# A change to a kernel

A Trainium2 kernel in raw Bass. Each change is traced through the code before it is run; then its result is given, and at the end why.

## The inputs

The reference program's inputs, by name, type and shape:

~~~text
x: float32 [8, 256, 128]
ctx_1024: float32 [8, 1601, 128]
itok_BxSx64_0_2047: int32 [8, 256, 64]
L0_xattn_Wq: float32 [128, 128]
L0_xattn_bq: float32 [128]
L0_xattn_Wkv: float32 [128, 256]
L0_xattn_bkv: float32 [256]
L0_xattn_Wo: float32 [128, 128]
L0_xattn_bo: float32 [128]
L0_ffn_w1: float32 [8, 352, 128]
L0_ffn_w2: float32 [8, 128, 352]
L0_ffn_w3: float32 [8, 352, 128]
L0_ffn_new_w1: float32 [1, 352, 128]
L0_ffn_new_w2: float32 [1, 128, 352]
L0_ffn_new_w3: float32 [1, 352, 128]
L0_ffn_gate_weight: float32 [8, 128]
L0_ffn_new_gate_weight: float32 [1, 128]
L0_ffn_gate_bias: float32 [1]
L1_xattn_W_q: float32 [128, 128]
L1_xattn_W_kv_down: float32 [128, 128]
L1_xattn_W_kv_up: float32 [256, 128]
L1_xattn_W_out: float32 [128, 128]
L1_ffn_gate_w: float32 [8, 128]
L1_ffn_w_gate: float32 [8, 128, 176]
L1_ffn_w_up: float32 [8, 128, 176]
L1_ffn_w_down: float32 [8, 176, 128]
L1_ffn_sw_gate: float32 [128, 176]
L1_ffn_sw_up: float32 [128, 176]
L1_ffn_sw_down: float32 [176, 128]
L1_ffn_shared_gate_w: float32 [1, 128]
~~~

## The kernel

This version passes the check below. Parts that the changes do not touch are left out, as marked.

~~~python
import numpy as np
import concourse.bass as bass
from concourse import mybir
from contextlib import ExitStack
P = 128
NB, NQ, D = 8, 256, 128
NS = NQ // P
NK = 1601
NK1 = 256
NIDX = 64
H, HD = 16, 8
NP = H // 2
SLOT = 64
KC = (NK + P - 1) // P
KLAST = NK - (KC - 1) * P
KC1 = NK1 // P
V1 = HD + 1
QPART = (0, 1, 2, 0, 1, 0)
KPART = (0, 0, 0, 1, 1, 2)
NT = len(QPART)
KROWS = NT * HD
MROWS = KROWS + 3
SCALE = float(HD) ** -0.5
EPS = 1e-5
NE = 9
# ... lines 26 to 28 left out
NEG = -1e30
CWP = 32
CWR = 2 * CWP + NE
NPS = 6
NHV = 6
QD = 32
TWO_ONES = float(np.array([1.0, 1.0], np.float32).view(np.uint16)[1::2].copy().view(np.float32)[0])
NM = 4
KM = (NK + NM - 1) // NM
MMAX = 512
def rows(c, total):
    return min(P, total - c * P)
def build(nc, x, ctx_in, itok, Wq, bq, Wkv, bkv, Wo, bo, w1, w2, w3, nw1, nw2, nw3, gw, ngw, gb,
          Wq1, Wd1, Wu1, Wout1, gw1, wg, wu, wd, swg, swu, swd, sgw, out):
    f32, bf16, i32, u32 = mybir.dt.float32, mybir.dt.bfloat16, mybir.dt.int32, mybir.dt.uint32
    ALU, ACT, AX = mybir.AluOpType, mybir.ActivationFunctionType, mybir.AxisListType.X
    k_parts = nc.dram_tensor("k_parts", [3, P, NK], bf16, kind="Internal").ap()
    k1_parts = nc.dram_tensor("k1_parts", [3, P, NK1], bf16, kind="Internal").ap()
    with ExitStack() as es:
        def sb(name, shape, dt=f32):
            return es.enter_context(nc.sbuf_tensor(name, shape, dt))
        def psum(name, width):
            return es.enter_context(nc.psum_tensor(name, [P, width], f32))
# ... lines 52 to 61 left out
        sel = [sb("sel0", [CWR, F0], bf16), sb("sel1", [CWR, F1], bf16)]
        sq_nat = sb("sq_nat", [P, 5, P])
        ident, identb = sb("ident", [P, P]), sb("identb", [P, P], bf16)
        iota_i, iota_f, iotab = sb("iota_i", [P, P], i32), sb("iota_f", [P, P]), sb("iotab", [P, P], bf16)
        comb = sb("comb", [P, 2 * V1])
# ... lines 67 to 73 left out
        kf, kres = big[:, 0:NK], big[:, 1602:1602 + NK]
        kpart = [big[:, 3204 + 802 * t:3204 + 802 * (t + 1)].bitcast(bf16)[:, 0:NK] for t in range(3)]
        w1_nat = big[:, 0:NC0 * P].rearrange("p (c d) -> p c d", d=P)
        w3_nat = big[:, 4096:4096 + NC0 * P].rearrange("p (c d) -> p c d", d=P)
        kst = sb("kst", [P, NP, NK + 1], bf16)
        w2_nat = kst[:, :, :].rearrange("p a k -> p (a k)").bitcast(f32)[:, 0:F0]
        k1st = sb("k1st", [P, NP, NK1], bf16)
        vaug, v1aug = sb("vaug", [P, KC, H, V1]), sb("v1aug", [P, KC1, H, V1])
        ctx_sb, ctxT = sb("ctx_sb", [P, KC, D]), sb("ctxT", [P, NK])
        cT = sb("cT", [P, NK1])
        kpart1 = [sb(f"kpart1_{t}", [P, NK1], bf16)[:, :] for t in range(3)]
        qs, qres = sb("qs", [P, NS, H, HD]), sb("qres", [P, NS, H, HD])
        qst = sb("qst", [P, NS, H, SLOT], bf16)
        qa = sb("qa", [P, NP, NS, P], bf16)
        qb = sb("qb", [P, 2, 2, NQ], bf16)
        mx = sb("mx", [P, 2, NS, 2, NM])
        mx1 = sb("mx1", [P, NP, 2, NS])
        nm, nmr = sb("nm", [P, 2, NS, 2]), sb("nmr", [P, NS, 2])
        probs = sb("probs", [P, NPS, 512])
        kf1, kres1 = probs[:, 2, 0:NK1], probs[:, 2, NK1:2 * NK1]
        oT = sb("oT", [P, NQ])
        raw = sb("raw", [P, NS, H, V1])
        att, attT = sb("att", [P, NS, H, HD]), sb("attT", [P, NQ])
        rec = sb("rec", [P, NS, H])
        idx_i, idx_f = sb("idx_i", [P, NS, NIDX], i32), sb("idx_f", [P, NS, NIDX])
        idx_t, idx_hi, idx_lo = (sb(n, [P, P]) for n in ("idx_t", "idx_hi", "idx_lo"))
        idx_c = sb("idx_c", [P, P, 2], bf16)
        cntT = sb("cntT", [P, KC1, NQ])
        maskT, maskq = sb("maskT", [P, KC1, NQ], bf16), sb("maskq", [P, NS, NK1], bf16)
        lz, le, ls = sb("lz", [P, NS, NE]), sb("le", [P, NS, NE]), sb("ls", [P, NS, NE])
        lneg, lsum, lrec = sb("lneg", [P, NS]), sb("lsum", [P, NS]), sb("lrec", [P, NS])
# ... lines 105 to 110 left out
        th, gt, hu = (big[:, 5632 + 768 * k:5632 + 768 * (k + 1)].rearrange("p (n q) -> p n q", q=NQ) for k in range(3))
        hid = probs[:, 0:2, :].rearrange("p a (b q) -> p (a b) q", b=2)
        a0, a1 = psum("a0", 1024), psum("a1", 1024)
        bs = [psum(f"b{k}", 512) for k in range(3)]
        ob = psum("ob", 512)
        quarter = [a0[:, 0:512], a0[:, 512:1024], a1[:, 0:512], a1[:, 512:1024]]
        gu_bank = quarter[0:3]
        cb_bank = bs[0:2]
        cnt_bank = [bs[1], ob]
        side_bank = [bs[2][:, :], quarter[3]]
        bsb = [b[:, :].bitcast(bf16) for b in bs]
        all_bank = [(bs[2][:, :].bitcast(bf16), quarter[3].bitcast(bf16)), (bsb[0], bsb[1])]
        norm_bank, q_bank = [quarter[3], quarter[0]], [bs[2][:, :], quarter[2]]
        first_sem = [None]
        def sem(name):
            s = es.enter_context(nc.semaphore(name))
            if first_sem[0] is None:
                first_sem[0] = s.num
            last_sem[0] = s.num
            return s
# ... lines 131 to 134 left out
        q_psum, qst_ready, all_psum, all_read = (sem(n) for n in ("q_psum", "qst_ready", "all_psum", "all_read"))
# ... lines 136 to 138 left out
        pair_ready, pair_read, m1_ready = sem("pair_ready"), sem("pair_read"), sem("m1_ready")
        b1_ready, b1_read, pv1_done, oT1_ready = (sem(n) for n in ("b1_ready", "b1_read", "pv1_done", "oT1_ready"))
# ... lines 141 to 158 left out
        def meet(eng, k):
            eng.drain().then_inc(met, 1)
            eng.wait_ge(go[k], 1)
            eng.sem_clear(go[k])
        class Steps:
            def __init__(self, eng, s):
                self.eng, self.s, self.n = eng, s, 0
            def do(self, ins):
                self.n += 1
                ins.then_inc(self.s, 1)
            def wait(self):
                self.eng.wait_ge(self.s, self.n)
            def link(self, ins):
                self.do(ins)
                self.wait()
# ... lines 174 to 190 left out
        def _(sp):
            def load_x(b):
                sp.dma_start(xs[0][:, :, :], x[b].rearrange("a (s p) d -> p (a s) d", p=P)).then_inc(x_in, 16)
                sp.dma_start(idx_i[:, :, :], itok[b].rearrange("a (s p) k -> p (a s) k", p=P)).then_inc(idx_in, 16)
            def load_ctx(b):
                sp.dma_start(ctx_sb[:, 0:KC - 1, :],
                             ctx_in[b, 0:(KC - 1) * P, :].rearrange("a (c p) d -> p (a c) d", p=P)).then_inc(ctx_in_s, 16)
                sp.dma_start(ctx_sb[0:KLAST, KC - 1, :],
                             ctx_in[b, (KC - 1) * P:NK, :].rearrange("a k d -> (a k) d")).then_inc(ctx_in_s, 16)
            def spread(parts, scratch, dst, done, filled, ready):
                for t in range(3):
# ... lines 202 to 205 left out
                    for hh in range(2):
                        for term in range(NT):
                            if KPART[term] == t:
                                r = SLOT * hh + HD * term
                                sp.dma_start(dst[r:r + HD, :, 0:src.shape[3]], src[hh]).then_inc(filled, 16)
            sp.dma_start(w1_nat[:, 0:22, :], w1.rearrange("e i d -> (e i) d").rearrange("(c p) d -> p c d", p=P)).then_inc(w_in, 16)
            sp.dma_start(w1_nat[:, 22:24, :], nw1[0, 0:256, :].rearrange("(c p) d -> p c d", p=P)).then_inc(w_in, 16)
# ... lines 213 to 217 left out
            sp.dma_start(w2_nat[:, 8 * I0:F0], nw2[0]).then_inc(w_in, 16)
            sp.dma_start(sq_nat[:, 0, :], Wq1).then_inc(w_in, 16)
            sp.dma_start(sq_nat[:, 1, :], Wd1).then_inc(w_in, 16)
            sp.dma_start(sq_nat[:, 2:4, :], Wu1.rearrange("(c p) d -> p c d", p=P)).then_inc(w_in, 16)
            sp.dma_start(sq_nat[:, 4, :], Wout1).then_inc(w_in, 16)
            for k, (a, b) in enumerate(((gw, ngw), (gw1, sgw))):
                sp.dma_start(gT_nat[k][0:8, :], a).then_inc(w_in, 16)
# ... lines 225 to 260 left out
            with sp.Fori(0, NB) as i:
# ... lines 262 to 272 left out
                sp.wait_ge(att_done, 2)
                spread(kpart1, k1_parts, k1st, kw1_done, k1st_in, kp1_ready)
                sp.wait_ge(x_ready, 4)
                sp.dma_start(out[bass.ds(i, 1)].rearrange("a (s p) d -> p (a s) d", p=P), xs[4][:, :, :]).then_inc(out_stored, 16)
                close()
            sp.wait_ge(out_stored, 16)
        NH0 = NP * NS * NM
        PARTS = NS * NM
        NG = (KC + 1) // 2
        NX, NX1 = NP * KC, NP * KC1
        Q_AT, O_AT, C_AT = KC - 3, 1, 5
        CTX = 2
        START, LEAD, LAG = 10, 12, 3
        fills0 = [("q", 0)]
        for x in range(NX):
            p, c = divmod(x, KC)
            fills0.append(("e", x))
            if c == C_AT and p >= 1:
                fills0.append(("c", p - 1))
            if c == Q_AT and p + 1 < NP:
                fills0.append(("q", p + 1))
        fills0.append(("c", NP - 1))
        fills1 = [("q", 0)]
        for p in range(NP):
            fills1 += [("e", 2 * p), ("e", 2 * p + 1)]
            if p + 1 < NP:
                fills1.append(("q", p + 1))
            if p >= 2:
                fills1.append(("c", p - 2))
        fills1 += [("c", NP - 2), ("c", NP - 1)]
        COUNT = (20, 36, 96, 108)
        fill0, fill1 = ({f: n for n, f in enumerate(fills)} for fills in (fills0, fills1))
        def group(x):
            return NG * (x // KC) + x % KC // 2
        def pair_rows(x):
            return probs[:, x % NPS, :].rearrange("p (h q) -> p h q", h=2)
        @block.tensor
        def _(pe):
            def keep_clock(n):
                for _ in range(n):
                    pe.matmul(quarter[1], identb[:, :], identb[:, :].unsqueeze(1).to_broadcast([P, 4, P]), start=True, stop=True)
            def norm_T(n, last):
                pe.wait_ge(ln_ready, n)
                for s in range(NS):
                    m = pe.transpose(norm_bank[not last][:, s * P:(s + 1) * P], xn[:, s, :], ident[:, :])
                m.then_inc(xT_psum, 1)
            def project(n, src, w, last):
                pe.wait_ge(xT_ready, n)
                for s in range(NS):
                    m = pe.matmul(q_bank[not last][:, s * P:(s + 1) * P], src[:, s * P:(s + 1) * P], w, start=True, stop=True)
                m.then_inc(q_psum, 1)
            def all_queries(n, layer):
                pe.wait_ge(qst_ready, n)
                for half in range(2):
                    for k in range(8):
                        p, s = divmod(half * 8 + k, NS)
                        m = pe.transpose(all_bank[layer][half][:, k * P:(k + 1) * P],
                                         qst[:, s, 2 * p:2 * p + 2, :].rearrange("p h r -> p (h r)"), identb[:, :])
                    m.then_inc(all_psum, 1)
            def index_T():
                pe.wait_ge(idxf_ready, 1)
                pe.transpose(quarter[3][:, NQ:NQ + P], idx_f[:, :, :].rearrange("p s k -> p (s k)"), ident[:, :]).then_inc(idxT_psum, 1)
            def pair_queries(p, e, ready, b_rdy, b_rd):
                pe.wait_ge(ready, p + 1)
                if e >= 3:
                    pe.wait_ge(b_rd, e - 2)
                for s in range(NS):
                    m = pe.transpose(bsb[e % 3][:, s * P:(s + 1) * P],
                                     qst[:, s, 2 * p:2 * p + 2, :].rearrange("p h r -> p (h r)"), identb[:, :])
                m.then_inc(b_rdy, 1)
            def attend_T(layer):
                pe.wait_ge(at_ready, layer + 1)
                for s in range(NS):
                    m = pe.transpose(quarter[0][:, s * P:(s + 1) * P], att[:, s, :, :].rearrange("p h d -> p (h d)"), ident[:, :])
                m.then_inc(atT_psum, 1)
            def attend_out(layer, w):
                pe.wait_ge(atT_ready, layer + 1)
                for s in range(NS):
                    m = pe.matmul(quarter[2][:, s * P:(s + 1) * P], attT[:, s * P:(s + 1) * P], w, start=True, stop=True)
                m.then_inc(o_psum, 1)
            def max_part(k):
# ... lines 354 to 362 left out
                m.then_inc(part_ready, 1)
            def combine(p, e, o_rdy, b_rdy, b_rd):
                pe.wait_ge(o_rdy, p + 1)
                pe.wait_ge(b_rd, e - 2)
                for s in range(NS):
                    m = pe.matmul(bs[e % 3][:, s * 2 * V1:(s + 1) * 2 * V1], oT[:, s * P:(s + 1) * P], comb[:, :],
                                  start=True, stop=True)
                m.then_inc(b_rdy, 1)
# ... lines 371 to 396 left out
                def parts(upto):
                    while done[0] < min(upto, NH0):
                        max_part(done[0])
                        done[0] += 1
# ... lines 401 to 421 left out
            def context_T(g):
                if g == 3:
                    pe.wait_ge(ctxT_ready, 1)
                for c in range(4 * g, min(4 * g + 4, KC)):
                    kn = rows(c, NK)
                    m = pe.transpose(bs[g % 3][:, (c % 4) * P:(c % 4) * P + kn], ctx_sb[0:kn, c, :], ident[0:kn, 0:kn])
                m.then_inc(ctxT_psum, 1)
            def count(q0, q1):
                if q0 == 0:
                    pe.wait_ge(onehot_ready, NP)
                    pe.wait_ge(onehotv_ready, NP)
                    pe.wait_ge(b_read, len(fills0))
                for q in range(q0, q1):
                    for s in range(NS):
                        cnt = cnt_bank[s][:, 0:P * KC1].rearrange("p (q c) -> p q c", c=KC1)
                        m = pe.matmul(cnt[:, q, :], onehot[s * NIDX:(s + 1) * NIDX, q, :], idx_c[s * NIDX:(s + 1) * NIDX, q, :],
                                      start=True, stop=True)
                if q1 == P:
                    m.then_inc(cnt_psum, 1)
            def mask_T():
                pe.wait_ge(x_ready, 2)
                for n in range(NS * KC1):
                    s, c = divmod(n, KC1)
                    m = pe.transpose(ob[:, :].bitcast(bf16)[:, n * P:(n + 1) * P], maskT[:, c, s * P:(s + 1) * P], identb[:, :])
                m.then_inc(maskq_psum, 1)
            def attention1():
                pe.wait_ge(maskq_ready, 1)
                pe.wait_ge(side_act, 8)
                def max_pair(p):
                    bank = (a0, a1)[p % 2]
                    if p % 4 == 0:
                        pe.wait_ge(all_read, p // 4 + 1)
                    if p >= 2:
                        pe.wait_ge(pair_read, p - 1)
                    for hh in range(2):
                        o = SLOT * hh
                        cols = bank[:, hh * 512:(hh + 1) * 512].rearrange("p (s k) -> p s k", s=NS)
                        for s in range(NS):
                            pe.matmul(cols[:, s, :], identb[:, :], maskq[:, s, :], start=True, stop=False)
                            m = pe.matmul(cols[:, s, :], qa[o:o + SLOT, p, s, :], k1st[o:o + SLOT, p, :], start=False, stop=True)
                    m.then_inc(pair_ready, 1)
                def scores1(x):
                    e = fill1["e", x]
                    p, c = divmod(x, KC1)
                    if c == 0:
                        pe.wait_ge(b1_read, fill1["q", p] + 1)
                    if e >= 3:
                        pe.wait_ge(b1_read, e - 2)
                    pe.matmul(bs[e % 3][:, :], identb[:, :], maskT[:, c, :].unsqueeze(1).to_broadcast([P, 2, NQ]), start=True, stop=False)
                    pe.matmul(bs[e % 3][:, :], k1st[:, p, c * P:(c + 1) * P], qb[:, p % 2, :, :].rearrange("p h q -> p (h q)"),
                              start=False, stop=True).then_inc(b1_ready, 1)
                def weigh1(p):
                    pe.wait_ge(mulv, p + 1)
                    pe.wait_ge(mulp, p + 1)
                    if p >= 1:
                        pe.wait_ge(oT1_ready, p)
                    for c in range(KC1):
                        for hh in range(2):
                            q = QD * (2 * hh + c)
                            m = pe.matmul(ob[q:q + V1, 0:NQ], v1aug[:, c, 2 * p + hh, :],
                                          probs[:, (KC1 * p + c) % NPS, hh * NQ:(hh + 1) * NQ],
                                          start=True, stop=True, tile_position=(0, q))
                    m.then_inc(pv1_done, 1)
                max_pair(0)
                max_pair(1)
                for kind, n in fills1:
                    if kind == "q":
                        pair_queries(n, fill1[kind, n], m1_ready, b1_ready, b1_read)
                        if n == 0:
                            max_pair(2)
                        if n >= 2:
                            weigh1(n - 2)
                    elif kind == "e":
                        scores1(n)
                        if n % 2 == 1 and n // 2 + 3 < NP:
                            max_pair(n // 2 + 3)
                        if n == NX1 - 1:
                            weigh1(NP - 2)
                    else:
                        if n == NP - 1:
                            weigh1(NP - 1)
                        combine(n, fill1[kind, n], oT1_ready, b1_ready, b1_read)
                pe.drain().then_inc(att_done, 1)
            def next_keys(g):
                if g == 0:
                    pe.wait_ge(ctxT_ready, 4)
                if g >= 2:
                    pe.wait_ge(side_act, g - 1)
                n = min(MMAX, NK - g * MMAX)
                pe.matmul(side_bank[g % 2][:, 0:n], wkv_sb[:, 0:D], ctxT[:, g * MMAX:g * MMAX + n],
                          start=True, stop=True).then_inc(side_psum, 1)
            def next_values(g0, g1):
                for g in range(g0, g1):
                    pe.wait_ge(side_act, g + 3)
                    for c in range(4 * g, min(4 * g + 4, KC)):
                        kn = rows(c, NK)
                        m = pe.matmul(side_bank[g % 2][0:kn, (c % 4) * P:(c % 4 + 1) * P], ctxT[:, c * P:c * P + kn], wkv_sb[:, D:2 * D],
                                      start=True, stop=True)
                    m.then_inc(side_psum, 1)
            def next_latent1():
                pe.wait_ge(side_act, 8)
                pe.matmul(side_bank[0][:, 0:NK1], wd1T[:, :], ctxT[:, 0:NK1], start=True, stop=True).then_inc(side1_psum, 1)
            def next_keys1():
                pe.wait_ge(side1_act, 1)
                pe.matmul(side_bank[1][:, 0:NK1], wu1T[:, 0:D], cT[:, :], start=True, stop=True).then_inc(side1_psum, 1)
                for c in range(KC1):
                    m = pe.matmul(side_bank[0][:, c * P:(c + 1) * P], cT[:, c * P:(c + 1) * P], wu1T[:, D:2 * D], start=True, stop=True)
                m.then_inc(side1_psum, 1)
            def experts(l):
# ... lines 531 to 533 left out
                for s in range(NS):
                    m = pe.matmul(bs[0][:, s * NE:(s + 1) * NE], xnT[:, s * P:(s + 1) * P], gT[l][:, :], start=True, stop=True)
                m.then_inc(gate_psum[l], 1)
                if l == 0:
                    count(COUNT[3], P)
                def gate_up(c):
                    if c >= 3:
                        pe.wait_ge(hu_done[l], c - 2)
                    n = rows(c, ftot)
                    pe.matmul(gu_bank[c % 3][0:n, 0:NQ], wga[:, c * P:c * P + n], xnT[:, :], start=True, stop=True)
                    pe.matmul(gu_bank[c % 3][0:n, NQ:2 * NQ], wua[:, c * P:c * P + n], xnT[:, :], start=True, stop=True).then_inc(gu_ready[l], 1)
                def weights(c):
                    if c >= 2:
                        pe.wait_ge(hid_ready[l], c - 1)
                    n = rows(c, ftot)
                    pe.matmul(cb_bank[c % 2][0:n, 0:NQ], sel[l][:, c * P:c * P + n], cwT[:, :], start=True, stop=True).then_inc(cb_ready[l], 1)
                def down(c):
                    pe.wait_ge(hid_ready[l], c + 1)
                    n = rows(c, ftot)
                    for s in range(NS):
                        m = pe.matmul(ob[:, s * P:(s + 1) * P], hid[0:n, c % 4, s * P:(s + 1) * P], wda[0:n, c, :],
                                      start=(c == 0 and s == 0), stop=(c == nch - 1), skip_group_check=True)
                    m.then_inc(down_done[l], 1)
# ... lines 557 to 615 left out
            with pe.Fori(0, NB):
# ... lines 617 to 627 left out
                next_values(2, 4)
                norm_T(2, False)
                keep_clock(2)
                project(2, xnT, wq1T[:, :], False)
                keep_clock(8)
                all_queries(1, 1)
# ... lines 634 to 641 left out
                keep_clock(10)
                norm_T(3, False)
                keep_clock(2)
                experts(1)
                meet(pe, 0)
        @block.scalar
        def _(act):
            def copy(o, i):
                return act.activation(o, i, ACT.Copy)
            def all_queries(n, layer):
                for half in range(2):
                    act.wait_ge(all_psum, n + half + 1)
                    copy(qa[:, 4 * half:4 * half + 4, :, :].rearrange("p a s q -> p (a s q)"), all_bank[layer][half]).then_inc(all_read, 1)
            def pair_queries(p, e, b_rdy, b_rd):
                act.wait_ge(b_rdy, e + 1)
                act.activation(qb[0:SLOT, p % 2, 0, :], bsb[e % 3][0:SLOT, 0:NQ], ACT.Copy)
                copy(qb[SLOT:P, p % 2, 1, :], bsb[e % 3][SLOT:P, 0:NQ]).then_inc(b_rd, 1)
            def evacuate(p, pv, o_rdy, count):
                act.wait_ge(pv, count)
                copy(oT[:, :], ob[:, 0:NQ]).then_inc(o_rdy, 1)
            def combined(p, e, b_rdy, b_rd):
                act.wait_ge(b_rdy, e + 1)
                copy(raw[:, :, 2 * p:2 * p + 2, :].rearrange("p s h d -> p s (h d)"),
                     bs[e % 3][:, 0:NS * 2 * V1].rearrange("p (s n) -> p s n", s=NS)).then_inc(b_rd, 1)
            def attention0():
                for kind, n in fills0:
                    e = fill0[kind, n]
                    if kind == "q":
                        pair_queries(n, e, b_ready, b_read)
                    elif kind == "c":
                        if n == NP - 1:
                            evacuate(n, pv_done, oT_ready, NG * NP)
                        combined(n, e, b_ready, b_read)
                    else:
                        act.wait_ge(b_ready, e + 1)
                        if n >= NPS:
                            act.wait_ge(pv_done, group(n - NPS) + 1)
                        p, c = divmod(n, KC)
                        kn = rows(c, NK)
                        act.activation(probs[0:kn, n % NPS, :], bs[e % 3][0:kn, :], ACT.Exp).then_inc(b_read, 1)
                        if c == O_AT and p >= 1:
                            evacuate(p - 1, pv_done, oT_ready, NG * p)
            def attention1():
                all_queries(0, 1)
                for kind, n in fills1:
                    e = fill1[kind, n]
                    if kind == "q":
                        pair_queries(n, e, b1_ready, b1_read)
                    elif kind == "c":
                        if n >= NP - 2:
                            evacuate(n, pv1_done, oT1_ready, n + 1)
                        combined(n, e, b1_ready, b1_read)
                    else:
                        act.wait_ge(b1_ready, e + 1)
                        if n >= NPS:
                            act.wait_ge(pv1_done, (n - NPS) // 2 + 1)
                        act.activation(probs[:, n % NPS, :], bs[e % 3][:, :], ACT.Exp).then_inc(b1_read, 1)
                        if n % 2 == 0 and n >= 4:
                            evacuate(n // 2 - 2, pv1_done, oT1_ready, n // 2 - 1)
            def next_context():
                for g in range(4):
                    n = min(MMAX, NK - g * MMAX)
                    act.wait_ge(ctxT_psum, g + 1)
                    copy(ctxT[:, g * MMAX:g * MMAX + n], bs[g % 3][:, 0:n]).then_inc(ctxT_ready, 1)
            def next_keys(g):
                n = min(MMAX, NK - g * MMAX)
                act.wait_ge(side_psum, g + 1)
                act.activation(kf[:, g * MMAX:g * MMAX + n], side_bank[g % 2][:, 0:n], ACT.Identity,
                               bias=bk_col[:, 0:1]).then_inc(side_act, 1)
            def key_part(g):
                n = min(MMAX, NK - g * MMAX)
                act.wait_ge(side_act, g + 1)
                m = copy(kpart[0][:, g * MMAX:g * MMAX + n], kf[:, g * MMAX:g * MMAX + n])
                if g == 3:
                    m.then_inc(kp_ready, 1)
            def next_values():
                for g in range(4):
                    act.wait_ge(side_psum, g + 5)
                    nc_ = min(4, KC - 4 * g)
                    kn = rows(4 * g, NK)
                    copy(vaug[0:kn, 4 * g:4 * g + nc_, :, 0:HD],
                         side_bank[g % 2][0:kn, 0:nc_ * P].rearrange("p (c h d) -> p c h d", c=nc_, h=H)).then_inc(side_act, 1)
            def next_keys1():
                act.wait_ge(side1_psum, 1)
                copy(cT[:, :], side_bank[0][:, 0:NK1]).then_inc(side1_act, 1)
                act.wait_ge(side1_psum, 2)
                copy(kf1, side_bank[1][:, 0:NK1]).then_inc(side1_act, 1)
                act.wait_ge(side1_act, 2)
                copy(kpart1[0], kf1).then_inc(kp1_ready, 1)
                act.wait_ge(side1_psum, 3)
                copy(v1aug[:, :, :, 0:HD], side_bank[0][:, 0:NK1].rearrange("p (c h d) -> p c h d", c=KC1, h=H)).then_inc(side1_act, 1)
            def experts(l):
                nch, ftot = ((NC0, F0), (NC1, F1))[l]
                act.wait_ge(lz_ready[l], 1)
                act.activation(le[:, :, :], lz[:, :, :], ACT.Exp).then_inc(le_ready[l], 1)
                for c in range(nch):
                    n = rows(c, ftot)
# ... lines 739 to 746 left out
            for l in range(2):
                act.wait_ge(sel_part, l + 1)
                for t in (1, 2):
                    copy(sel[l][CWP * t:CWP * t + NE, :], sel[l][0:NE, :]).then_inc(sel_done, 1)
            for g, (dst, srcs) in enumerate(stages):
                if g % 2 == 1:
                    act.wait_ge(stage_psum, g + 1)
                    np_, w = dst.shape
                    copy(dst, quarter[g % 4][0:np_, 0:w]).then_inc(stage_act, 1)
            act.wait_ge(w2_in, 16 * 15)
            act.wait_ge(stage_psum, len(stages))
# ... lines 758 to 778 left out
        def _(dve):
            def norm_stats(src, st):
                for s in range(NS):
                    st.do(dve.bn_stats(stats[:, s, :], src[:, s, :]))
                st.wait()
                for s in range(NS):
                    st.do(dve.bn_aggr(mv[:, s, :], stats[:, s, :]))
                st.wait()
                dve.tensor_scalar(veps[:, :, :], mv[:, :, 1:2], EPS, None, ALU.add).then_inc(mv_ready, 1)
            def norm_apply(n, src):
                dve.wait_ge(rstd_ready, n)
                for s in range(NS):
                    m = dve.tensor_scalar(xn[:, s, :], src[:, s, :], mv[:, s, 0:1], rstd[:, s, :], ALU.subtract, ALU.mult)
                m.then_inc(ln_ready, 1)
            def norm_T(n, dst, last):
                dve.wait_ge(xT_psum, n)
                if last:
                    dve.wait_ge(idxT_psum, 1)
                    dve.tensor_copy(idx_t[:, :], quarter[3][:, NQ:NQ + P]).then_inc(idxt_ready, 1)
                dve.tensor_copy(dst, norm_bank[not last][:, 0:NQ]).then_inc(xT_ready, 1)
# ... lines 799 to 817 left out
            def high_parts(st):
                st.link(dve.tensor_copy(qst[:, :, :, 0:8], qs[:, :, :, :]))
                return dve.tensor_tensor(qres[:, :, :, :], qs[:, :, :, :], qst[:, :, :, 0:8], ALU.subtract)
            def low_parts(st):
                st.link(dve.tensor_copy(qst[:, :, :, 8:16], qres[:, :, :, :]))
                st.do(dve.tensor_tensor(qst[:, :, :, 16:24], qres[:, :, :, :], qst[:, :, :, 8:16], ALU.subtract))
                st.do(dve.tensor_copy(qst[:, :, :, 24:40], qst[:, :, :, 0:16]))
                dve.tensor_copy(qst[:, :, :, 40:48], qst[:, :, :, 0:8]).then_inc(qst_ready, 1)
            def normalise(layer, h0, h1, st):
                dve.wait_ge((b_read, b1_read)[layer], (fill0, fill1)[layer]["c", h1 // 2 - 1] + 1)
                st.link(dve.reciprocal(rec[:, :, h0:h1], raw[:, :, h0:h1, HD]))
                return dve.tensor_tensor(att[:, :, h0:h1, :], raw[:, :, h0:h1, 0:HD],
                                         rec[:, :, h0:h1].unsqueeze(3).to_broadcast([P, NS, h1 - h0, HD]), ALU.mult)
# ... lines 831 to 838 left out
            def attention0():
                def join(p):
                    dve.wait_ge(part_read, PARTS * (p + 1))
                    if p >= 2:
                        dve.wait_ge(m_ready, p - 1)
                    dve.tensor_reduce(nm[:, p % 2, :, :].rearrange("p s h -> p (s h)"), mx[:, p % 2, :, :, :].rearrange("p s h j -> p (s h) j"),
                                      AX, ALU.min).then_inc(nm_ready, 1)
                for k in range(NH0):
                    u, j = divmod(k, NM)
                    p, s = divmod(u, NS)
                    dve.wait_ge(part_ready, k + 1)
                    if k % PARTS == 0 and p >= 2:
                        dve.wait_ge(nm_ready, p - 1)
                    n = min(KM, NK - j * KM)
                    dve.tensor_reduce(mx[:, p % 2, s, :, j], (a0, a1)[k % 2][:, :].rearrange("p (h k) -> p h k", h=2)[:, :, 0:n], AX, ALU.max,
                                      negate=True).then_inc(part_read, 1)
                    if k % PARTS == PARTS - 1:
                        join(p)
                    if k % PARTS < NHV:
                        q = 16 * p + k % PARTS
                        m = dve.tensor_scalar(onehot[:, q, :], iotab[:, :], idx_lo[:, q:q + 1], None, ALU.is_equal)
                        if k % PARTS == NHV - 1:
                            m.then_inc(onehotv_ready, 1)
            def attention1(st):
                for p in range(NP + 2):
                    if p < NP:
                        dve.wait_ge(pair_ready, p + 1)
                        dve.tensor_reduce(mx1[:, p, :, :].rearrange("p h s -> p (h s)"), (a0, a1)[p % 2][:, :].rearrange("p (n k) -> p n k", k=NK1),
                                          AX, ALU.max, negate=True).then_inc(pair_read, 1)
                    if p >= 2:
                        x = KC1 * (p - 2)
                        dve.wait_ge(b1_read, fill1["e", x] + 1)
                        dve.tensor_tensor(pair_rows(x), pair_rows(x), cntT[:, 0, :].unsqueeze(1).to_broadcast([P, 2, NQ]),
                                          ALU.mult).then_inc(mulv, 1)
            def routing(l, st):
                dve.wait_ge(gate_psum[l], 1)
                g = bs[0][:, 0:NS * NE].rearrange("p (s e) -> p s e", s=NS)
                if l == 0:
                    st.link(dve.tensor_tensor(ls[:, :, :], g, gb_bc[:, :].unsqueeze(1).to_broadcast([P, NS, NE]), ALU.add))
                    dve.tensor_scalar(lz[:, :, :], ls[:, :, :], -1.0, None, ALU.mult).then_inc(lz_ready[l], 1)
                    dve.wait_ge(le_ready[l], 1)
                    st.link(dve.tensor_scalar(lz[:, :, :], le[:, :, :], 1.0, None, ALU.add))
                    st.link(dve.reciprocal(ls[:, :, :], lz[:, :, :]))
                else:
                    st.link(dve.tensor_reduce(lneg[:, :], g[:, :, 0:8], AX, ALU.max, negate=True))
                    dve.tensor_tensor(lz[:, :, 0:8], g[:, :, 0:8], lneg[:, :].unsqueeze(2).to_broadcast([P, NS, 8]), ALU.add)
                    dve.tensor_scalar(lz[:, :, 8:9], g[:, :, 8:9], -1.0, None, ALU.mult).then_inc(lz_ready[l], 1)
                    dve.wait_ge(le_ready[l], 1)
                    st.link(dve.tensor_reduce(lsum[:, :], le[:, :, 0:8], AX, ALU.add))
                    st.link(dve.reciprocal(lrec[:, :], lsum[:, :]))
                    st.link(dve.tensor_tensor(ls[:, :, 0:8], le[:, :, 0:8], lrec[:, :].unsqueeze(2).to_broadcast([P, NS, 8]), ALU.mult))
                    st.do(dve.tensor_scalar(lz[:, :, 8:9], le[:, :, 8:9], 1.0, 2.0, ALU.add, ALU.mult))
                n = (NE, 8)[l]
                for s in range(NS):
                    st.do(dve.max(top[:, s, :], ls[:, s, 0:n]))
                st.wait()
                for s in range(NS):
                    st.do(dve.max_index(topi[:, s, :], top[:, s, :], ls[:, s, 0:n]))
                st.do(dve.scalar_tensor_tensor(out=wden[:, :], in0=top[:, :, 0], scalar=(1e-20, 0.0)[l], in1=top[:, :, 1],
                                               op0=ALU.add, op1=ALU.add))
                st.wait()
                st.do(dve.tensor_copy(topf[:, :, :], topi[:, :, 0:2]))
                st.link(dve.reciprocal(wrec[:, :], wden[:, :]))
                st.do(dve.scalar_tensor_tensor(out=wtop[:, :, :], in0=top[:, :, 0:2], scalar=0.5, in1=wrec[:, :].unsqueeze(2).to_broadcast([P, NS, 2]),
                                               op0=ALU.mult, op1=ALU.mult))
                st.link(dve.tensor_tensor(pick[:, :, :, 0:n].rearrange("p s t e -> p (s t) e"), iota_f[:, 0:n].unsqueeze(1).to_broadcast([P, 2 * NS, n]),
                                          topf[:, :, :].rearrange("p s t -> p (s t)").unsqueeze(2).to_broadcast([P, 2 * NS, n]), ALU.is_equal))
                st.link(dve.tensor_tensor(pick[:, :, :, 0:n].rearrange("p s t e -> p (s t) e"), pick[:, :, :, 0:n].rearrange("p s t e -> p (s t) e"),
                                          wtop[:, :, :].rearrange("p s t -> p (s t)").unsqueeze(2).to_broadcast([P, 2 * NS, n]), ALU.mult))
                st.do(dve.tensor_tensor(cw[:, :, 0:n], pick[:, :, 0, 0:n], pick[:, :, 1, 0:n], ALU.add))
                if l == 1:
                    st.do(dve.reciprocal(cw[:, :, 8:9], lz[:, :, 8:9]))
                st.wait()
                st.link(dve.tensor_copy(cwp[:, :, 0:NE], cw[:, :, :]))
                st.link(dve.tensor_tensor(cwr[:, :, :], cw[:, :, :], cwp[:, :, 0:NE], ALU.subtract))
                st.link(dve.tensor_copy(cwp[:, :, CWP:CWP + NE], cwr[:, :, :]))
                dve.tensor_tensor(cwp[:, :, 2 * CWP:2 * CWP + NE], cwr[:, :, :], cwp[:, :, CWP:CWP + NE], ALU.subtract).then_inc(cwp_ready[l], 1)
            def take_counts(st):
                dve.wait_ge(cnt_psum, 1)
                for s in range(NS):
                    st.do(dve.tensor_copy(cntT[:, :, s * P:(s + 1) * P].rearrange("p c q -> p q c"),
                                          cnt_bank[s][:, 0:P * KC1].rearrange("p (q c) -> p q c", c=KC1)))
                st.wait()
                dve.tensor_scalar(maskT[:, :, :], cntT[:, :, :], 0.0, NEG, ALU.is_equal, ALU.mult).then_inc(cnt_ready, 1)
            def experts(l, xin, xout, st):
                nch, ftot = ((NC0, F0), (NC1, F1))[l]
# ... lines 925 to 927 left out
                def hidden(c):
                    n = rows(c, ftot)
                    dve.wait_ge(hu_done[l], c + 1)
                    dve.wait_ge(cb_ready[l], c + 1)
                    if c >= 4:
                        dve.wait_ge(down_done[l], c - 3)
                    dve.tensor_tensor(hid[0:n, c % 4, :], hu[0:n, c % 3, :], cb_bank[c % 2][0:n, 0:NQ], ALU.mult).then_inc(hid_ready[l], 1)
                for c in range(nch):
# ... lines 936 to 940 left out
                    if c == 0:
                        dve.wait_ge(cwT_psum[l], 1)
                        dve.tensor_copy(cwT[:, :], bsb[0][0:CWR, 0:NQ]).then_inc(cwT_ready[l], 1)
                    if c >= 1:
                        hidden(c - 1)
# ... lines 946 to 977 left out
            dve.memset(cwp[:, :, :], 0.0).then_inc(pre_dve, 1)
            dve.memset(qb[:, :, :, :], 0.0).then_inc(pre_dve, 1)
            dve.memset(neg_half[:, :, :], -0.5).then_inc(pre_dve, 1)
            dve.memset(ob[:, :], 0.0).then_inc(pre_dve, 1)
            dve.wait_ge(w2_in, 16 * 15)
            dve.tensor_copy(xn[:, 0, :], bv_col[:, 0:1].to_broadcast([P, P])).then_inc(pre_bv, 1)
            dve.wait_ge(pre_dve, 8)
            st.do(dve.tensor_scalar(bqs[:, :], bqs[:, :], SCALE, None, ALU.mult))
# ... lines 986 to 991 left out
            dve.memset(kst[:, :, :].rearrange("p a k -> p (a k)").bitcast(f32), TWO_ONES).then_inc(kst_one, 1)
            dve.memset(k1st[:, :, :].rearrange("p a k -> p (a k)").bitcast(f32), TWO_ONES).then_inc(kst_one, 1)
            norm_T(1, attT[:, :], True)
            scale_queries(1, 0, st)
# ... lines 996 to 1016 left out
        def _(pool):
            def rstd_of(n):
                pool.wait_ge(mv_ready, n)
                pool.tensor_tensor(rstd[:, :, :], veps[:, :, :], neg_half[:, :, :], ALU.pow).then_inc(rstd_ready, 1)
            def next_x():
                pool.wait_ge(idx_in, 16)
                pool.tensor_copy(idx_f[:, :, :], idx_i[:, :, :]).then_inc(idxf_ready, 1)
                pool.wait_ge(x_in, 16)
                st.link(pool.tensor_tensor(x0b[:, :, :], xs[0][:, :, :], bo_bc[:, :].unsqueeze(1).to_broadcast([P, NS, D]), ALU.add))
            def next_indices():
                pool.wait_ge(idxt_ready, 1)
                st.link(pool.tensor_scalar(idx_hi[:, :], idx_t[:, :], float(P), None, ALU.is_ge))
                st.link(pool.tensor_copy(idx_c[:, :, 1], idx_hi[:, :]))
                st.link(pool.tensor_scalar(idx_c[:, :, 0], idx_t[:, :], float(P), None, ALU.is_lt))
                st.link(pool.tensor_scalar(idx_hi[:, :], idx_hi[:, :], float(P), None, ALU.mult))
                st.link(pool.tensor_tensor(idx_lo[:, :], idx_t[:, :], idx_hi[:, :], ALU.subtract))
            def low_parts():
                pool.wait_ge(qres_ready, 1)
                st.link(pool.tensor_copy(qst[:, :, :, 8:16], qres[:, :, :, :]))
                st.link(pool.tensor_tensor(qst[:, :, :, 16:24], qres[:, :, :, :], qst[:, :, :, 8:16], ALU.subtract))
                st.link(pool.tensor_copy(qst[:, :, :, 24:40], qst[:, :, :, 0:16]))
                pool.tensor_copy(qst[:, :, :, 40:48], qst[:, :, :, 0:8]).then_inc(qst_ready, 1)
            def max_parts(src, p, ready, st):
                def col(t):
                    return qst[:, :, 2 * p:2 * p + 2, KROWS + t]
                st.link(pool.tensor_copy(col(0), src))
                st.link(pool.tensor_tensor(nmr[:, :, :], src, col(0), ALU.subtract))
                st.link(pool.tensor_copy(col(1), nmr[:, :, :]))
                pool.tensor_tensor(col(2), nmr[:, :, :], col(1), ALU.subtract).then_inc(ready, 1)
                pool.wait_ge(ready, p + 1)
            def attention0(st):
                for p in range(NP):
                    pool.wait_ge(nm_ready, p + 1)
                    max_parts(nm[:, p % 2, :, :], p, m_ready, st)
                    for q in range(16 * p + NHV, 16 * p + 16):
                        m = pool.tensor_scalar(onehot[:, q, :], iotab[:, :], idx_lo[:, q:q + 1], None, ALU.is_equal)
                    m.then_inc(onehot_ready, 1)
            def attention1(st):
                for p in range(NP + 1):
                    if p < NP:
                        pool.wait_ge(pair_read, p + 1)
                        max_parts(mx1[:, p, :, :].rearrange("p h s -> p s h"), p, m1_ready, st)
                    if p >= 1:
                        x = KC1 * (p - 1) + 1
                        pool.wait_ge(b1_read, fill1["e", x] + 1)
                        pool.tensor_tensor(pair_rows(x), pair_rows(x), cntT[:, 1, :].unsqueeze(1).to_broadcast([P, 2, NQ]),
                                           ALU.mult).then_inc(mulp, 1)
            def split(src, res, parts, ready, res_ready):
                pool.wait_ge(ready, 1)
                pool.tensor_tensor(res, src, parts[0], ALU.subtract).then_inc(res_ready, 1)
                pool.wait_ge(res_ready, 1)
                pool.tensor_copy(parts[1], res).then_inc(ready, 1)
                pool.wait_ge(ready, 2)
                pool.tensor_tensor(parts[2], res, parts[1], ALU.subtract).then_inc(ready, 1)
                pool.wait_ge(ready, 3)
            def next_keys():
                split(kf, kres, kpart, kp_ready, kres_ready)
            def next_keys1():
                split(kf1, kres1, kpart1, kp1_ready, kres1_ready)
            st = Steps(pool, pool_step)
            st.do(pool.memset(ident[:, :], 0.0))
            st.do(pool.memset(identb[:, :], 0.0))
            st.do(pool.iota(iota_i[:, :], pattern=[[1, P]], base=0, channel_multiplier=0))
            st.wait()
            pool.affine_select(out=ident[:, :], in_=ident[:, :], compare_op=ALU.not_equal, fill=1.0, base=0,
                               pattern=[[-1, P]], channel_multiplier=1).then_inc(const_ready, 1)
            pool.affine_select(out=identb[:, :], in_=identb[:, :], compare_op=ALU.not_equal, fill=1.0, base=0,
                               pattern=[[-1, P]], channel_multiplier=1).then_inc(const_ready, 1)
            st.do(pool.tensor_copy(iota_f[:, :], iota_i[:, :]))
# ... lines 1086 to 1122 left out
_INS = ['x', 'ctx_1024', 'itok_BxSx64_0_2047', 'L0_xattn_Wq', 'L0_xattn_bq', 'L0_xattn_Wkv', 'L0_xattn_bkv', 'L0_xattn_Wo',
# ... lines 1124 to 1127 left out
def kernel(**inputs):
# ... lines 1129 to 1133 left out
    for name in _INS:
        a = _np.ascontiguousarray(inputs[name])
        arrays[f"in_{name}"] = a
        args.append(nc.dram_tensor(f"in_{name}", a.shape, mybir.dt.from_np(a.dtype), kind="ExternalInput").ap())
    args.append(nc.dram_tensor("out_0", (NB, NQ, D), mybir.dt.float32, kind="ExternalOutput").ap())
# ... lines 1139 to 1142 left out
~~~

## The check

Each version is built for the chip and then run in the instruction-level simulator with its race detector on. The run must end, and the outputs must be finite and agree with the reference within bounds. A version can fail by a data race, a semaphore race, a deadlock, NaN or inf, wrong values, a read of memory that it has not written, or a refusal by the build. The simulator fills memory that was never written with NaN and refuses most reads of bytes that still belong to an earlier tile.

## Change 1, to the kernel above

~~~diff
--- before.py
+++ after.py
@@ -86,6 +86,7 @@
         qst = sb("qst", [P, NS, H, SLOT], bf16)
         qa = sb("qa", [P, NP, NS, P], bf16)
         qb = sb("qb", [P, 2, 2, NQ], bf16)
+        qp = sq_nat[:, 0:2, :].bitcast(bf16)
         mx = sb("mx", [P, 2, NS, 2, NM])
         mx1 = sb("mx1", [P, NP, 2, NS])
         nm, nmr = sb("nm", [P, 2, NS, 2]), sb("nmr", [P, NS, 2])
@@ -293,19 +294,17 @@
                 fills0.append(("q", p + 1))
         fills0.append(("c", NP - 1))
         fills1 = [("q", 0)]
-        for p in range(NP):
-            fills1 += [("e", 2 * p), ("e", 2 * p + 1)]
+        for p in range(NP + 3):
             if p + 1 < NP:
                 fills1.append(("q", p + 1))
-            if p >= 2:
-                fills1.append(("c", p - 2))
-        fills1 += [("c", NP - 2), ("c", NP - 1)]
+            if p < NP:
+                fills1 += [("e", 2 * p), ("e", 2 * p + 1)]
+            if p >= 3:
+                fills1.append(("c", p - 3))
         COUNT = (20, 36, 96, 108)
         fill0, fill1 = ({f: n for n, f in enumerate(fills)} for fills in (fills0, fills1))
         def group(x):
             return NG * (x // KC) + x % KC // 2
-        def pair_rows(x):
-            return probs[:, x % NPS, :].rearrange("p (h q) -> p h q", h=2)
         @block.tensor
         def _(pe):
             def keep_clock(n):
@@ -454,22 +453,28 @@
                     if p >= 2:
                         pe.wait_ge(pair_read, p - 1)
                     for hh in range(2):
-                        o = SLOT * hh
-                        cols = bank[:, hh * 512:(hh + 1) * 512].rearrange("p (s k) -> p s k", s=NS)
-                        for s in range(NS):
-                            pe.matmul(cols[:, s, :], identb[:, :], maskq[:, s, :], start=True, stop=False)
-                            m = pe.matmul(cols[:, s, :], qa[o:o + SLOT, p, s, :], k1st[o:o + SLOT, p, :], start=False, stop=True)
+                        pe.matmul(bank[:, hh * 512:(hh + 1) * 512], identb[:, :], maskq[:, :, :].rearrange("p s k -> p (s k)"),
+                                  start=True, stop=False, skip_group_check=True)
+                    for s in range(NS):
+                        for hh in range(2):
+                            o = SLOT * hh
+                            cols = bank[:, hh * 512:(hh + 1) * 512].rearrange("p (s k) -> p s k", s=NS)
+                            m = pe.matmul(cols[:, s, :], qa[o:o + SLOT, p, s, :], k1st[o:o + SLOT, p, :], start=False, stop=True,
+                                          skip_group_check=True)
                     m.then_inc(pair_ready, 1)
-                def scores1(x):
-                    e = fill1["e", x]
-                    p, c = divmod(x, KC1)
-                    if c == 0:
-                        pe.wait_ge(b1_read, fill1["q", p] + 1)
-                    if e >= 3:
-                        pe.wait_ge(b1_read, e - 2)
-                    pe.matmul(bs[e % 3][:, :], identb[:, :], maskT[:, c, :].unsqueeze(1).to_broadcast([P, 2, NQ]), start=True, stop=False)
-                    pe.matmul(bs[e % 3][:, :], k1st[:, p, c * P:(c + 1) * P], qb[:, p % 2, :, :].rearrange("p h q -> p (h q)"),
-                              start=False, stop=True).then_inc(b1_ready, 1)
+                def scores1(p):
+                    e = [fill1["e", 2 * p + hh] for hh in range(2)]
+                    pe.wait_ge(b1_read, max(fill1["q", p] + 1, e[1] - 2))
+                    for hh in range(2):
+                        pe.matmul(bs[e[hh] % 3][:, :], identb[:, :], maskT[:, :, :].rearrange("p c q -> p (c q)"),
+                                  start=True, stop=False, skip_group_check=True)
+                    for c in range(KC1):
+                        for hh in range(2):
+                            o = SLOT * hh
+                            m = pe.matmul(bs[e[hh] % 3][:, c * NQ:(c + 1) * NQ], k1st[o:o + SLOT, p, c * P:(c + 1) * P],
+                                          qp[o:o + SLOT, p % 2, :], start=False, stop=True, skip_group_check=True)
+                            if c == KC1 - 1:
+                                m.then_inc(b1_ready, 1)
                 def weigh1(p):
                     pe.wait_ge(mulv, p + 1)
                     pe.wait_ge(mulp, p + 1)
@@ -479,28 +484,25 @@
                         for hh in range(2):
                             q = QD * (2 * hh + c)
                             m = pe.matmul(ob[q:q + V1, 0:NQ], v1aug[:, c, 2 * p + hh, :],
-                                          probs[:, (KC1 * p + c) % NPS, hh * NQ:(hh + 1) * NQ],
+                                          probs[:, (2 * p + hh) % NPS, c * NQ:(c + 1) * NQ],
                                           start=True, stop=True, tile_position=(0, q))
                     m.then_inc(pv1_done, 1)
                 max_pair(0)
                 max_pair(1)
-                for kind, n in fills1:
-                    if kind == "q":
-                        pair_queries(n, fill1[kind, n], m1_ready, b1_ready, b1_read)
-                        if n == 0:
-                            max_pair(2)
-                        if n >= 2:
-                            weigh1(n - 2)
-                    elif kind == "e":
-                        scores1(n)
-                        if n % 2 == 1 and n // 2 + 3 < NP:
-                            max_pair(n // 2 + 3)
-                        if n == NX1 - 1:
-                            weigh1(NP - 2)
-                    else:
-                        if n == NP - 1:
-                            weigh1(NP - 1)
-                        combine(n, fill1[kind, n], oT1_ready, b1_ready, b1_read)
+                pair_queries(0, fill1["q", 0], m1_ready, b1_ready, b1_read)
+                max_pair(2)
+                pe.wait_ge(all_read, 2)
+                for p in range(NP + 3):
+                    if p + 1 < NP:
+                        pair_queries(p + 1, fill1["q", p + 1], m1_ready, b1_ready, b1_read)
+                    if p < NP:
+                        scores1(p)
+                    if p >= 3:
+                        combine(p - 3, fill1["c", p - 3], oT1_ready, b1_ready, b1_read)
+                    if p >= 2 and p - 2 < NP:
+                        weigh1(p - 2)
+                    if p + 3 < NP:
+                        max_pair(p + 3)
                 pe.drain().then_inc(att_done, 1)
             def next_keys(g):
                 if g == 0:
@@ -656,6 +658,9 @@
                 act.wait_ge(b_rdy, e + 1)
                 act.activation(qb[0:SLOT, p % 2, 0, :], bsb[e % 3][0:SLOT, 0:NQ], ACT.Copy)
                 copy(qb[SLOT:P, p % 2, 1, :], bsb[e % 3][SLOT:P, 0:NQ]).then_inc(b_rd, 1)
+            def pair_queries1(p, e):
+                act.wait_ge(b1_ready, e + 1)
+                copy(qp[:, p % 2, :], bsb[e % 3][:, 0:NQ]).then_inc(b1_read, 1)
             def evacuate(p, pv, o_rdy, count):
                 act.wait_ge(pv, count)
                 copy(oT[:, :], ob[:, 0:NQ]).then_inc(o_rdy, 1)
@@ -683,21 +688,21 @@
                             evacuate(p - 1, pv_done, oT_ready, NG * p)
             def attention1():
                 all_queries(0, 1)
-                for kind, n in fills1:
-                    e = fill1[kind, n]
-                    if kind == "q":
-                        pair_queries(n, e, b1_ready, b1_read)
-                    elif kind == "c":
-                        if n >= NP - 2:
-                            evacuate(n, pv1_done, oT1_ready, n + 1)
-                        combined(n, e, b1_ready, b1_read)
-                    else:
-                        act.wait_ge(b1_ready, e + 1)
-                        if n >= NPS:
-                            act.wait_ge(pv1_done, (n - NPS) // 2 + 1)
-                        act.activation(probs[:, n % NPS, :], bs[e % 3][:, :], ACT.Exp).then_inc(b1_read, 1)
-                        if n % 2 == 0 and n >= 4:
-                            evacuate(n // 2 - 2, pv1_done, oT1_ready, n // 2 - 1)
+                pair_queries1(0, fill1["q", 0])
+                for p in range(NP + 3):
+                    if p + 1 < NP:
+                        pair_queries1(p + 1, fill1["q", p + 1])
+                    if p < NP:
+                        for n in (2 * p, 2 * p + 1):
+                            e = fill1["e", n]
+                            act.wait_ge(b1_ready, e + 1)
+                            if n >= NPS:
+                                act.wait_ge(pv1_done, (n - NPS) // 2 + 1)
+                            act.activation(probs[:, n % NPS, :], bs[e % 3][:, :], ACT.Exp).then_inc(b1_read, 1)
+                    if p >= 3:
+                        combined(p - 3, fill1["c", p - 3], b1_ready, b1_read)
+                    if p >= 2 and p - 2 < NP:
+                        evacuate(p - 2, pv1_done, oT1_ready, p - 1)
             def next_context():
                 for g in range(4):
                     n = min(MMAX, NK - g * MMAX)
@@ -866,9 +871,9 @@
                         dve.tensor_reduce(mx1[:, p, :, :].rearrange("p h s -> p (h s)"), (a0, a1)[p % 2][:, :].rearrange("p (n k) -> p n k", k=NK1),
                                           AX, ALU.max, negate=True).then_inc(pair_read, 1)
                     if p >= 2:
-                        x = KC1 * (p - 2)
+                        x = 2 * (p - 2)
                         dve.wait_ge(b1_read, fill1["e", x] + 1)
-                        dve.tensor_tensor(pair_rows(x), pair_rows(x), cntT[:, 0, :].unsqueeze(1).to_broadcast([P, 2, NQ]),
+                        dve.tensor_tensor(probs[:, x % NPS, :], probs[:, x % NPS, :], cntT[:, :, :].rearrange("p c q -> p (c q)"),
                                           ALU.mult).then_inc(mulv, 1)
             def routing(l, st):
                 dve.wait_ge(gate_psum[l], 1)
@@ -1057,9 +1062,9 @@
                         pool.wait_ge(pair_read, p + 1)
                         max_parts(mx1[:, p, :, :].rearrange("p h s -> p s h"), p, m1_ready, st)
                     if p >= 1:
-                        x = KC1 * (p - 1) + 1
+                        x = 2 * (p - 1) + 1
                         pool.wait_ge(b1_read, fill1["e", x] + 1)
-                        pool.tensor_tensor(pair_rows(x), pair_rows(x), cntT[:, 1, :].unsqueeze(1).to_broadcast([P, 2, NQ]),
+                        pool.tensor_tensor(probs[:, x % NPS, :], probs[:, x % NPS, :], cntT[:, :, :].rearrange("p c q -> p (c q)"),
                                            ALU.mult).then_inc(mulp, 1)
             def split(src, res, parts, ready, res_ready):
                 pool.wait_ge(ready, 1)
~~~

### Trace

1. Hunks in order.
- New name `qp`, a bf16 view of `sq_nat[:, 0:2, :]`.
- `fills1` gets a new order; `pair_rows` is removed.
- `max_pair`: one mask matmul per bank of `a0`/`a1`, then four K=64 products.
- `scores1` takes a pair: one bank of `bs` per head, K=64 products from `qp`, two `b1_ready` increments.
- `weigh1` reads `probs[:, (2p+hh) % NPS, c*NQ:...]`.
- The PE drive loop is rewritten, with a new `wait_ge(all_read, 2)`.
- ACT gets `pair_queries1`, and its `attention1` loop is rewritten.
- DVE and Pool multiply whole `probs` slots by all of `cntT`.

2. `fills1` by hand: q0=0, q1=1, e0=2, e1=3, q2=4, e2=5, e3=6, q3=7, e4=8, e5=9, q4=10, e6=11, e7=12, c0=13, q5=14, e8=15, e9=16, c1=17, ..., q7=22, e12=23, e13=24, c3=25, e14=26, e15=27, c4=28, c5=29, c6=30, c7=31. That is 32 entries, as before. PE issues `pair_queries(p+1)`, `scores1(p)`, `combine(p-3)`; ACT consumes in that order. Index n therefore matches the n-th `b1_ready` and `b1_read`. In `scores1`, the increments come at c=1, hh=0 and then hh=1, so e0 precedes e1. The Trainium skill's tensor-engine page says matmuls complete in program order, so each increment also covers the same bank's c=0 product and mask.

3. `qp` shape and life. `sq_nat` is f32 [P, 5, 128]; two rows viewed as bf16 give [P, 2, 256], and NQ=256. Rows 0 and 1 were loaded with Wq1 and Wd1, before the batch loop. Could ACT overwrite weights still needed? Later products use `wq1T` and `wd1T`, not `sq_nat`. ACT passes `act.wait_ge(stage_psum, len(stages))` before the batches, and PE order puts the setup transposes ahead of the `b1_ready` it waits on. The stage list is left out; no printed line in the loop reads `sq_nat`. The bitcast keeps a contiguous last dimension.

4. First read of `qp`. `copy(qp[:, p % 2, :], bsb[e % 3][:, 0:NQ])` writes all 128 partitions; `scores1(p)` waits `b1_read >= fill1["q", p] + 1`. For p=0 that is 1, for p=1 it is 2, for p=7 it is 23. Nothing is read unwritten. Reuse: q2 goes to slot 0 in ACT's iteration 1, after exps e0 and e1 that waited `b1_ready >= 4`, which means `scores1(0)` finished. Closed by that wait.

5. Bank reuse in `scores1`: the wait is `max(q+1, e[1]-2)`.
- p=0: max(1, 1)=1; banks 2 and 0. Bank 0 held q0, read at count 1. Bank 2 held side work, which ACT evacuates; PE waits `side_act` 8, and the layer-1 side copies would have to precede ACT's first `b1_read`. ACT's loop body is left out; the old e1 used bank 2 behind the same count of 1.
- p=1: max(2, 4)=4; bank 2 held index 2, bank 0 held index 3: both read.
- p=3: e=11, 12, wait 10; bank 2 held 8, bank 0 held 9: read.
- p=7: e=26, 27, wait 25; banks held 23 and 24: read.

6. Is q1 at index 1 written into `bs[1]` too early? `pair_queries` waits on `b_rd` only for e>=3, and `bs[1]` is `all_bank[1][1]`, which ACT copies into `qa`. The new `pe.wait_ge(all_read, 2)` stands before `pair_queries(1)`. q0 in `bs[0]` is covered by `max_pair(0)`'s `all_read >= 1`. Ordered.

7. Accumulation in `max_pair`. The mask matmul with `start=True` writes all 512 columns of one bank and sets their bits; later `start=False` products over 256-column halves add. `maskq` flattened as (s k) matches `cols[:, s, :]`. No second start clears the bank. `skip_group_check` already appears in `down`, so it is a known argument.

8. Row tiles. The hh=0 products use partitions 0-63, hh=1 use 64-127, and the skill's PSUM page says different row tiles must not write one bank together. In `max_pair`, hh=0 writes only columns 0:512 and hh=1 only 512:1024, separate banks. In `scores1`, e[0]%3 and e[1]%3 always differ, as consecutive indices. Both operands of each product start at `o`. No collision.

9. Values in `scores1`. Before, `qb` zeroed the other head's rows, so K=128 gave per-head scores; now K=64 over the head's own rows gives the same sum. The spare rows of each slot were already multiplied. Bank hh holds columns c*256+q. `maskT` and `cntT`, both [P, KC1, NQ], flatten to (c q) and match. `weigh1` takes slot (2p+hh), columns of c, with `v1aug[:, c, 2p+hh, :]` at quadrant 2hh+c: the same output layout for `combine`.

10. `probs` slots. Exp n waits `pv1_done >= (n-6)//2+1`: n=6 waits 1 and reuses slot 0 of pair 0; n=9 waits 2, slot 3 of pair 1. `weigh1(p)` waits `mulv` and `mulp` at p+1; DVE takes x=2(p-2), even, after `fill1["e", x]+1`; Pool takes the odd x. Pair p is slots 2p, 2p+1, so each is multiplied once. Slot 2 also holds `kf1`/`kres1`: exp 2 comes after q2, which waited `m1_ready >= 3` from Pool; Pool's `split` ends by waiting on its last increment. Whether `split` precedes Pool's attention is in left-out lines.

11. `oT` and `ob`. ACT in iteration 3 does combined(0), waiting `b1_ready >= 14`, then evacuate(1); so `combine(0)` has read `oT` before it is rewritten. `weigh1(1)` waits `oT1_ready >= 1`, so `ob` has been copied. `combine(0)` waits 1, with `oT` holding pair 0; the next `oT` write cannot precede it. At the tail: PE p=9 does combine(6), waiting 7, then weigh1(7), waiting 7 from evacuate(6) in ACT's p=8; p=10 does combine(7), waiting 8 from evacuate(7) in ACT's p=9. Held.

12. Deadlock, iteration by iteration. PE p=1: q2 needs `m1_ready` 3, so Pool must finish x=1, needing `b1_read` 4, from `scores1(0)`, already issued. PE p=2: q3 needs `m1_ready` 4, from `pair_read` 4, from `max_pair(3)`, issued at the end of p=0; DVE's p=2 multiply needs only `b1_read` 3. `weigh1(0)` needs DVE p=2, which needs `max_pair(2)`, issued early. PE p=3: `scores1(3)` needs 10, i.e. exp 5, which has no `pv1_done` wait; combine(0) needs 11, ACT's q4 copy; weigh1(1) needs DVE p=3. ACT's exp 6 needs weigh1(0), issued at p=2. PE p=4: index 14 needs 12 (exp 6), `scores1(4)` needs 14 (combined 0). p=7: `scores1(7)` needs 25; exp 14 needs `pv1_done` 5, weigh1(4) at p=6. p=8: combine(5) needs 27, exp 14's read. No cycle.

13. Users outside: `normalise` looks up `fill1["c", h1//2-1]`, still present and in order, with 32 for h1=16. `keep_clock` on `quarter[1]` follows `pair_queries(7)`, whose `m1_ready` 8 implies `pair_read` 8. No printed line still calls `pair_rows`; left-out parts of `scores`/`weigh` are not visible.

14. Weighing. No fault was found in the printed lines. The riskiest access is ACT's write of `qp` over `sq_nat`: ordered after the setup reads by `act.wait_ge(stage_psum, len(stages))`, and against `scores1` by the exps' `b1_ready` waits. The `bs[1]` write of q1 is closed by `pe.wait_ge(all_read, 2)`. Residual doubt lies in left-out users of `sq_nat` or `pair_rows`, and in the three-dimensional bitcast. The forecast is a pass.

Verdict before the run: it passes the check (chance of passing: 86 in 100).

### Result

The version passed the check. It also gave the right result on a Trainium2 chip.

## Why change 1 passed

A near version failed with a data race:

~~~text
PsumBankConflict: PSUM bank conflict (core 0): PE WRITE(b1) and the earlier Activation READ(b1) both use PSUM bank 5, partitions 0-31, and nothing orders them: the earlier instruction is Activation instruction #219 and engine PE is only synchronized with Activation instructions through #218.
Prior Instruction I-2695 : ACT Activation wait:S[all_psum]>=2 out=[dt.bfloat16@qa_set+1024:[[2048, 128], [1, 1024]]] in=[dt.bfloat16@b1_set:[[1024, 128], [1, 1024]], 0, 1, 0] func=ActivationFunctionType.Copy  update:S[all_read]++1
[cut]
~~~

From that version to this one:

~~~diff
--- before.py
+++ after.py
@@ -492,4 +492,5 @@
                 pair_queries(0, fill1["q", 0], m1_ready, b1_ready, b1_read)
                 max_pair(2)
+                pe.wait_ge(all_read, 2)
                 for p in range(NP + 3):
                     if p + 1 < NP:
~~~

The weak point is the first reuse of `bs[1]`. For layer 1, `all_bank[1][1]` is `bsb[1]`, which ACT's second `all_queries` copy reads into `qa`.

The new `fills1` puts q1 at index 1, so `pair_queries(1)` transposes into `bsb[1]`. Its `b_rd` wait is skipped because `if e >= 3` is false. `m1_ready >= 2` comes from Pool, and `max_pair(0)` waits only for `all_read >= 1`, the first copy. `max_pair(4)`, which waits for 2, is issued later.

The kernel before the change had e0 at index 1. `scores1(0)` waited for `b1_read >= 1`, which ACT raises only after both `all_queries` copies. The reordering lost that cover; `pe.wait_ge(all_read, 2)` restores the order before the q1 transposes.

The near version differs only by that line. Its message names ACT's read of b1 that waits `S[all_psum]>=2`, instruction #219, with PE synchronized only through #218, likely the first copy. The PE write's own line is cut off, but the added wait removes the race, and the first PE write to `bs[1]` after that wait is the q1 transpose.

The rule comes from the message: a PE write and an ACT read of one bank and partitions need an ordering. The Trainium skill's PSUM page agrees, saying that the hardware reports such a collision as an error. The near version on a chip: not run.

The trace in hindsight. The forecast was right. Step 6 decided it: it found `bs[1]` to be `all_bank[1][1]`, saw that the `b_rd` wait is skipped for e=1, and closed on `pe.wait_ge(all_read, 2)`, the line missing from the near version.

The 32 indices, the waits 1, 4, 10 and 25 in step 5, and the `pv1_done` values in steps 10 and 12 recount correctly.

Step 14 ranked the `qp` write first; the near run points to the `bs[1]` write, which it listed second.

Steps 3, 5, 10 and 13 leaned on left-out lines: the stage list, the side work in bank 2, Pool's order of `split`, and unseen callers of `pair_rows`. The pass settles these, and the bitcast of `sq_nat`, for the runs made.

To carry over. When a schedule is reordered over rotating PSUM banks, check for each bank's first use whether the wait that ordered it after the previous phase's reader still precedes it, especially where the reuse wait is skipped for the first few indices.
